# A change to a kernel

A Trainium2 kernel in raw Bass. Each change is traced through the code before it is run; then its result is given, and at the end why.

## The inputs

From the reference program:

~~~python
kernel_name = 'mk_flamingo_gated_d2_seqx_r8_421dc9'
~~~

The reference program's inputs, by name, type and shape:

~~~text
x: float32 [4, 256, 256]
ctx_1024: float32 [4, 256, 128]
mask_BxS2_bf1: bool [4, 256]
g_xattn: float32 [2]
g_ffn: float32 [2]
L0_xattn_in_proj_w: float32 [256, 128]
L0_xattn_conv_w: float32 [256, 1, 4]
L0_xattn_conv_b: float32 [256]
L0_xattn_x_proj_w: float32 [40, 256]
L0_xattn_dt_proj_w: float32 [256, 8]
L0_xattn_dt_proj_b: float32 [256]
L0_xattn_A_log: float32 [256, 16]
L0_xattn_D: float32 [256]
L0_ffn_gate_w: float32 [64, 256]
L0_ffn_wg: float32 [64, 256, 96]
L0_ffn_wu: float32 [64, 256, 96]
L0_ffn_wd: float32 [64, 96, 256]
L1_xattn_Wq: float32 [256, 2048]
L1_xattn_Wk: float32 [128, 1024]
L1_xattn_Wv: float32 [128, 1024]
L1_xattn_Wo: float32 [2048, 256]
L1_ffn_w1: float32 [1024, 256]
L1_ffn_b1: float32 [1024]
L1_ffn_ln_g: float32 [1024]
L1_ffn_ln_b: float32 [1024]
L1_ffn_w2: float32 [256, 1024]
L1_ffn_b2: float32 [256]
~~~

## The kernel

This version passes the check below. Parts that the changes do not touch are left out, as marked.

~~~python
from contextlib import ExitStack
import concourse.bass as bass
from concourse import mybir
ALU = mybir.AluOpType
ACT = mybir.ActivationFunctionType
AX = mybir.AxisListType
F32 = mybir.dt.float32
F32R = mybir.dt.float32r
BF16 = mybir.dt.bfloat16
I32 = mybir.dt.int32
U32 = mybir.dt.uint32
U8 = mybir.dt.uint8
P = 128
class Chain:
    def __init__(self, engine, sem):
        self.engine, self.sem, self.base, self.n = engine, sem, 0, 0
# ... lines 17 to 19 left out
    def wait(self, back=0):
# ... lines 21 to 24 left out
B, L, H, DM = 4, 256, 256, 128
NT = B * L // P
NS, NCONV, DTR = 16, 4, 8
DT = H // P
E, K, CAP, I = 64, 8, 64, 96
# ... lines 30 to 35 left out
GROUP = 4
RING = 4
NG = E // GROUP
# ... lines 39 to 41 left out
def build_program(nc, t, out):
    with ExitStack() as ctx:
# ... lines 44 to 48 left out
        ps = ctx.enter_context(nc.psum_tensor("ps", [P, 8, 512], F32))
        xrows = nc.dram_tensor("token_rows", (B * L + 1, ROW), F32, kind="Internal").ap()
        eout = nc.dram_tensor("expert_out", (SLOTS + 1, H), F32, kind="Internal").ap()
        ident = sb("ident", [P, P])
# ... lines 53 to 55 left out
        through = sb("through", [P, P], BF16)
# ... lines 57 to 70 left out
        idx_x = sb("idx_x", [P, NG * 2], I32)
# ... lines 72 to 86 left out
        share = ebuf[:, 6 * H:8 * H].rearrange("p (c e) -> p c e", c=NT)
# ... lines 88 to 130 left out
        mqk, nvo, folded = [], [], []
        for pair, name in ((mqk, "mqk"), (nvo, "nvo")):
# ... lines 133 to 136 left out
        mqk = [m[:].rearrange("p n (a b) -> p n a b", a=2) for m in mqk]
        with ExitStack() as high_scope:
            eo_hi = sb("eo_hi", [P, 2, 2, H], F32R, high_scope)
        w1T = sb("w1T", [P, 2, FI], BF16)
        with ExitStack() as low_scope:
            eo_lo = sb("eo_lo", [P, 2, 2, H], F32R, low_scope)
# ... lines 143 to 148 left out
        results = [xn[:, 4:6, :], xn[:, 6:8, :], pexp[:].rearrange("p (q n) e -> p q (n e)", q=2)]
# ... lines 150 to 171 left out
        slot_tok = spent[:, 1536:1536 + NG * 2]
        slot_share = spent[:, 1568:1568 + 2 * RING].rearrange("p (s q) -> p s q", s=RING)
# ... lines 174 to 182 left out
        def gate_up_slot(g):
            if g == NG - 1:
# ... lines 185 to 192 left out
        G = sb("G", [P, 2, K, H])
# ... lines 194 to 201 left out
        qT = [sb(f"qT{k}", [P, 2, L], F32R) for k in range(2)]
# ... lines 203 to 220 left out
        xnT3 = [sb(f"xnT3_{k}", [P, 2, 2, L], F32R) for k in range(2)]
# ... lines 222 to 270 left out
        d_eo = [sem(f"d_eo{k}") for k in range(3)]
# ... lines 272 to 274 left out
        wabs_ready, summed, wtern_ready = sem("wabs_ready"), sem("summed"), sem("wtern_ready")
        wternT_in_psum, wternT_ready, mask_ready = sem("wternT_in_psum"), sem("wternT_ready"), sem("mask_ready")
        xeT_in_psum, xeT_ready, gu_done = sem("xeT_in_psum"), sem("xeT_ready"), sem("gu_done")
        sg_ready, hg_ready, turned_h = sem("sg_ready"), sem("hg_ready"), sem("turned_h")
        hT_ready, down_done, eo_ready = sem("hT_ready"), sem("down_done"), sem("eo_ready")
        d_gath = [[sem(f"d_gath{cc}{half}") for half in range(2)] for cc in range(2)]
        eo_hi_ready, eo_lo_ready = sem("eo_hi_ready"), sem("eo_lo_ready")
        combined, ve3_ready, rstd3_ready = sem("combined"), sem("ve3_ready"), sem("rstd3_ready")
        xn3_ready, xnT3_in_psum, xnT3_hi, xnT3_ready = (sem("xn3_ready"), sem("xnT3_in_psum"), sem("xnT3_hi"),
                                                        sem("xnT3_ready"))
        c_hi, c_ready, rows_ready = sem("c_hi"), sem("c_ready"), sem("rows_ready")
        q_done, q_hi, q_ready = sem("q_done"), sem("q_hi"), sem("q_ready")
# ... lines 287 to 289 left out
        av_done, o_hi, o_ready, o_added = sem("av_done"), sem("o_hi"), sem("o_ready"), sem("o_added")
        x3_ready = sem("x3_ready")
        f_var = [sem("f_var0"), sem("f_var1")]
        f_root = [sem("f_root0"), sem("f_root1")]
        f_q, f_qT_in_psum, f_qT, f_h_done = sem("f_q"), sem("f_qT_in_psum"), sem("f_qT"), sem("f_h_done")
        f_h, f_silu, f_hn, f_scaled = sem("f_h"), sem("f_silu"), sem("f_hn"), sem("f_scaled")
        f_act = sem("f_act")
        f_hq, f_hqT_in_psum, f_hqT, f_y, f_out = (sem("f_hq"), sem("f_hqT_in_psum"), sem("f_hqT"), sem("f_y"),
                                                  sem("f_out"))
        f_mean = sem("f_mean")
        f_front, f_back = sem("f_front"), sem("f_back")
        f_gated, f_rest, f_last = sem("f_gated"), sem("f_rest"), sem("f_last")
        comb_steps, ln_steps = sem("comb_steps"), sem("ln_steps")
        def feeds(slot):
            return [(f, slot - NH * (f + 1)) for f in range(B - 1) if 0 <= slot - NH * (f + 1) <= 27]
        block = ctx.enter_context(nc.Block())
        def wait_count(engine, s, n):
            if not isinstance(n, int) or n > 0:
# ... lines 308 to 313 stand in the diff
        def _(sp_):
            dma = sp_.dma_start
            dma(ctx_tm[:], t["ctx_1024"].rearrange("b (c p) d -> p (b c) d", p=P)).then_inc(d_ctx, 16)
            with nc.allow_non_contiguous_dma(reason="a few hundred values"):
                dma(win[:], t["L0_xattn_in_proj_w"].rearrange("(t p) d -> p t d", p=P)).then_inc(d_win, 16)
                dma(convw[:], t["L0_xattn_conv_w"].rearrange("(t p) a k -> p t (a k)", p=P)).then_inc(d_win, 16)
                dma(xpw[:], t["L0_xattn_x_proj_w"]).then_inc(d_small, 16)
                dma(dtw[:], t["L0_xattn_dt_proj_w"].rearrange("(t p) r -> p t r", p=P)).then_inc(d_small, 16)
                dma(gw_nat[:], t["L0_ffn_gate_w"]).then_inc(d_small, 16)
                dma(convb[:], t["L0_xattn_conv_b"].rearrange("(t p) -> p t", p=P)).then_inc(d_small, 16)
                dma(dtb[:], t["L0_xattn_dt_proj_b"].rearrange("(t p) -> p t", p=P)).then_inc(d_small, 16)
                dma(dskip[:], t["L0_xattn_D"].rearrange("(t p) -> p t", p=P)).then_inc(d_small, 16)
                dma(alog[:], t["L0_xattn_A_log"].rearrange("(t p) n -> p t n", p=P)).then_inc(d_small, 16)
                dma(gates[:, 0:2], t["g_xattn"].partition_broadcast(P)).then_inc(d_small, 16)
                dma(gates[:, 2:4], t["g_ffn"].partition_broadcast(P)).then_inc(d_small, 16)
            dma(x[:], t["x"].rearrange("b (c p) h -> p (b c) h", p=P)).then_inc(d_x, 16)
            dma(mk8[:].rearrange("p b l -> p (b l)"),
                t["mask"].rearrange("b l -> (b l)").partition_broadcast(P)).then_inc(d_mask, 16)
            sp_.wait_ge(zeros_ready, 1)
            dma(xrows[B * L:B * L + 1], zeros[:]).then_inc(d_zero, 16)
            dma(eout[SLOTS:SLOTS + 1], zeros[:, 0:H]).then_inc(d_zero, 16)
            def gate_up_load(g):
                slot = gate_up_slot(g)
                if g == RING:
                    sp_.wait_ge(wqT_in_psum, NKV)
                elif RING < g < NG - 1:
                    sp_.wait_ge(gu_done, g - RING + (g > 2 * RING))
# ... lines 341 to 344 left out
            def down_load(g):
                slot = g % RING if g < NG - 1 else RING
                if RING <= g < NG - 1:
                    sp_.wait_ge(down_done, g - RING + 1)
# ... lines 349 to 353 left out
            sp_.wait_ge(d_zero, 32)
            sp_.wait_ge(dt_ready, 2)
            sp_.wait_ge(dtlow_ready, 3)
            sp_.wait_ge(mask_ready, 1)
            dma(wk, t["L1_xattn_Wk"]).then_inc(d_kv, 16)
            dma(wvv, t["L1_xattn_Wv"]).then_inc(d_kv, 16)
            for j in range(2):
                dma(wq[:, :, j, :], t["L1_xattn_Wq"][P * j:P * j + P, :].rearrange("p (g n) -> p g n", g=NKV))\
                    .then_inc(d_qo, 16)
            dma(wo[:], t["L1_xattn_Wo"].rearrange("(h p) n -> p h n", p=P)).then_inc(d_qo, 16)
            gate_up_load(NG - 1)
            down_load(NG - 1)
            for hb in range(2):
                sp_.wait_ge(xn_ready, 4 * hb + 4)
                dma(xrows[512 * hb:512 * hb + 512, 0:H].rearrange("(c p) h -> p c h", p=P),
                    xn[:, 4 * hb:4 * hb + 4, :]).then_inc(d_rows, 16)
                sp_.wait_ge(chosen_ready, 2 * hb + 2)
                dma(xrows[512 * hb:512 * hb + 512, H:].rearrange("(c p) e -> p c e", p=P),
                    share[:, 4 * hb:4 * hb + 4, :]).then_inc(d_rows, 16)
            sp_.wait_ge(mn_done, NKV)
            sp_.wait_ge(d_ffn, 48)
# ... lines 375 to 381 stand in the diff
            for g in range(NG + 2):
                if g < RING:
                    gate_up_load(g + RING + 1)
                elif RING < g < NG - 1 - RING:
                    gate_up_load(g + RING)
                if 0 <= g - 2 < NG - 1 - RING:
                    down_load(g - 2 + RING)
                if g > 1:
                    put(g - 2)
            sp_.wait_ge(down_done, NG)
            sp_.wait_ge(combined, 2)
            for dst, name in ((b1v, "L1_ffn_b1"), (lng, "L1_ffn_ln_g"), (lnb, "L1_ffn_ln_b"), (b2v, "L1_ffn_b2")):
                dma(dst, t[name].partition_broadcast(P)).then_inc(d_kv, 16)
            out_rows = out.rearrange("b (c p) h -> b p c h", p=P)
            for b in range(B):
                if b + 1 < B:
                    sp_.wait_ge(f_out, b + 1)
                    dma(out_rows[b], yb).then_inc(d_out, 16)
            for k in range(2):
                sp_.wait_ge(f_out, B + k)
                dma(out_rows[B - 1][:, k], yb[:, k]).then_inc(d_out, 16)
            sp_.wait_ge(d_out, 16 * B + 16)
            for k in range(3):
                sp_.wait_ge(d_eo[k], 16 * ((NG + 2 - k) // 3))
            sp_.wait_ge(d_zero, 32)
        @block.gpsimd
        def _(pool):
            chain = Chain(pool, pool_steps)
            nc.gpsimd.memset(ident[:], 0.0).then_inc(pool_steps, 1)
# ... lines 411 to 415 left out
            chain.link(nc.gpsimd.affine_select(out=ident[:], in_=ident[:], compare_op=ALU.not_equal, fill=1.0, base=0,
                                               pattern=[[-1, P]], channel_multiplier=1))
            nc.gpsimd.tensor_copy(identb[:], ident[:]).then_inc(consts_ready, 1)
# ... lines 419 to 444 left out
            def normal_rows(c):
                pool.wait_ge(rstd_ready, 2)
                nc.gpsimd.tensor_scalar(xn[:, c, :], x[:, c, :], mv[:, c, 0:1], rstd[:, c:c + 1],
                                        ALU.subtract, ALU.mult).then_inc(xn_ready, 1)
# ... lines 449 to 476 left out
            def take_rows(g):
                if g >= RING:
                    pool.wait_ge(hg_ready, g - RING + 1)
# ... lines 480 to 490 left out
            for g in range(RING, NG):
                take_rows(g)
            def gather(b, cc, k):
                if cc == 0 and k == 0:
# ... lines 495 to 497 left out
                col = K * (2 * b + cc) + k
                nc.gpsimd.indirect_dma_start(
                    G[:, cc, k, :], None, eout,
                    bass.IndirectOffsetOnAxis(ap=idx_g[:, col:col + 1], axis=0),
                    bounds_check=SLOTS, oob_is_err=False).then_inc(d_gath[cc][2 * k // K], 16)
# ... lines 503 to 536 left out
            for k in range(3):
                pool.wait_ge(d_eo[k], 16 * ((NG + 2 - k) // 3))
# ... lines 539 to 585 left out
        def _(act):
# ... lines 587 to 589 left out
            for k in range(2):
                act.wait_ge(ctxT_in_psum, k + 1)
                A(ctxT[:, 2 * k:2 * k + 2, PAD:], bank(k).rearrange("p (b l) -> p b l", b=2), ACT.Copy)\
                    .then_inc(ctxT_ready, 1)
            act.wait_ge(winT_in_psum, 1)
            A(winT[:, 1, 0, :], bank(4)[:, 0:P], ACT.Copy).then_inc(winT_ready, 1)
            act.wait_ge(winT_in_psum, 2)
            A(winT[:, 0], bank(5).rearrange("p (k e) -> p k e", k=NCONV), ACT.Copy).then_inc(winT_ready, 1)
            act.wait_ge(d_small, 144)
            def gate_rows(hb):
                for c in range(4 * hb, 4 * hb + 4):
                    A(sz[:, c, :], x[:, c, :], ACT.Silu, scale=rstd[:, c:c + 1], bias=nmr[:, c:c + 1])
# ... lines 602 to 612 left out
            for rows in (slice(64, 128), slice(0, 32)):
                A(split[rows, :], xdbl[rows, :], ACT.Copy).then_inc(split_high, 1)
            A(tg[:], gates[:], ACT.Tanh).then_inc(tg_ready, 1)
            A(amat[:], alog[:], ACT.Exp).then_inc(tg_ready, 1)
            for d in range(DT):
# ... lines 618 to 620 left out
                A(sp[2 * d + 1][:], sp[2 * d][:], ACT.Exp, scale=-1.0).then_inc(sp_exp, 1)
# ... lines 622 to 627 left out
            def decay(hb, m, j):
# ... lines 629 to 632 left out
                A(bank(d).rearrange("p (b l) -> p b l", b=2)[:, :, 1:],
                  dtv[:, d, 512 * hb:512 * hb + 512].rearrange("p (b l) -> p b l", b=2)[:, :, 1:],
                  ACT.Exp, scale=amat[:, d, bass.ds(2 * m + j // 2, 1)]).then_inc(da_ready, 1)
            def copy_b(hb, m, k):
                act.wait_ge(b_spread, 16 * hb + 2 * m + k + 1)
                wait_count(act, pool_dbu, 32 * hb + 2 * (2 * m + k) - 2)
                A(brow[:, k, :], bank(4), ACT.Copy).then_inc(b_copied, 1)
# ... lines 640 to 644 left out
            def rows_turned(hb, k):
                act.wait_ge(xnT_in_psum, 2 * hb + k + 1)
                A(dtv[:, k, 512 * hb:512 * hb + 512], bank(6 + k if hb else 5), ACT.Copy).then_inc(xnT_ready, 1)
# ... lines 648 to 650 left out
            def take_folded(n):
                g, k = n % NKV, 1 - n // NKV
                act.wait_ge(mn_done, n + 1)
                A((mqk, nvo)[k][0][:, 2 * g:2 * g + 2].rearrange("p a b c -> p (a b c)" if k == 0 else "p a b -> p (a b)"),
                  bank((n + 2) % 4), ACT.Copy)
                A(folded[k][:, 2 * g:2 * g + 2].rearrange("p a b -> p (a b)"), bank((n + 2) % 4), ACT.Copy)\
# ... lines 657 to 674 left out
            for n, k in enumerate((2, 3, 0, 1)):
                act.wait_ge(kvT_in_psum, n + 1)
                dst = (wkT, wvT)[k // 2]
                A(dst[:, 4 * (k % 2):4 * (k % 2) + 4, :].rearrange("p a b -> p (a b)"), bank(k), ACT.Copy)\
# ... lines 679 to 687 left out
            def turned_wq(g):
# ... lines 689 to 691 left out
                A(wqT[:, g % 2].rearrange("p a b -> p (a b)"), bank(6 + g % 2), ACT.Copy).then_inc(wqT_ready, 1)
            turned_wq(0)
            for g in range(NKV):
                if g + 1 < NKV:
                    turned_wq(g + 1)
                if g == 1:
                    act.wait_ge(idx_in_psum, 1)
                    act.wait_ge(cum_read, 2)
                    A(pos, counts, ACT.Copy).then_inc(pos_ready, 1)
# ... lines 701 to 703 left out
            def turn(g):
                act.wait_ge(xeT_in_psum, g + 1)
                wait_count(act, gu_done, g - 1)
                A(xeT[:, g % 2].rearrange("p q k c -> p (q k c)"), bank(g % 2), ACT.Copy).then_inc(xeT_ready, 1)
            def gate(g):
                act.wait_ge(gu_done, g + 1)
                wait_count(act, hg_ready, g - 1)
                A(sg[:, g % 2], bank(2 + g % 2)[:, 0:4 * I].rearrange("p (q i) -> p q i", q=2)[:, :, 0:I], ACT.Silu)\
                    .then_inc(sg_ready, 1)
            def turned_rows(g):
                act.wait_ge(turned_h, g + 1)
                wait_count(act, down_done, g - 1)
                A(hT[:, g % 2, :], ps[0:I, 6, 0:2 * P], ACT.Copy).then_inc(hT_ready, 1)
            def take_out(g):
                act.wait_ge(down_done, g + 1)
                act.wait_ge(hg_ready, g + 1)
                wait_count(act, d_eo[g % 3], 16 * (g // 3))
                wait_count(act, eo_lo_ready, g - 1)
                for q in range(2):
                    last = A(results[g % 3][:, q, :], ps[:, 4 + g % 2, H * q:H * q + H], ACT.Copy,
                             scale=slot_share[:, g % RING, q:q + 1])
                last.then_inc(eo_ready, 1)
# ... lines 726 to 731 stand in the diff
            for g in range(NG):
                if g + 2 < NG:
                    turn(g + 2)
                if g + 1 < NG:
                    gate(g + 1)
# ... lines 737 to 743 stand in the diff
                dst = w1T[:, k, :] if k < 2 else w2T[:, 4 * k - 8:4 * k - 4, :].rearrange("p a b -> p (a b)")
                A(dst, bank((k + 1) % 4).bitcast(BF16), ACT.Copy).then_inc(wternT_ready, 1)
            def context_high(b):
                wait_count(act, s_done, NH * (b - 1))
                A(cT[0][:, b % 2], ctxT[:, b, PAD:], ACT.Copy).then_inc(c_hi, 1)
            def context_rows(b):
# ... lines 750 to 762 stand in the diff
                wait_count(act, p_ready, i - 1)
                for tt in range(2):
                    last = A(pr[:, h % 2, tt, :], sneg[:, h % 2, tt, :], ACT.Exp, scale=-1.0,
                             bias=smin[:, h % 2, tt:tt + 1], accum_out=psum_[:, h % 2, tt:tt + 1])
                last.then_inc(p_exp, 1)
            def turned_p(b, h):
                i = NH * b + h
                act.wait_ge(pT_in_psum, i + 1)
                wait_count(act, av_done, i - 1)
                A(pT[:, h % 2].rearrange("p a b -> p (a b)"), bank(4), ACT.Copy).then_inc(pT_ready, 1)
            def o_high(b, h):
                i = NH * b + h
                act.wait_ge(av_done, i + 1)
                wait_count(act, o_added, i - 1)
                A(oT[0][:, h % 2], bank(3 + 2 * (h % 2))[:, 0:L], ACT.Copy).then_inc(o_hi, 1)
            def preload(at, function):
                A(spare_act[:, at:at + 1], mhalf[:, 0:1], function)
            def turned(f):
                act.wait_ge(f_qT_in_psum, f + 1)
                A(xqT, bank(2).bitcast(BF16)[:, 0:2 * H], ACT.Copy).then_inc(f_qT, 1)
            def silu(f, k):
                act.wait_ge(f_h, 2 * f + k + 1)
                wait_count(act, f_act, 6 * f)
                A(tanhs[k], hbuf[:, k, :], ACT.Tanh, scale=0.5).then_inc(f_silu, 1)
            def gelu(f, k):
                act.wait_ge(f_gated, 2 * f + k + 1)
                A(hbuf[:, k, :], hbuf[:, k, :], ACT.Gelu, scale=0.5, accum_out=fsum[:, k:k + 1]).then_inc(f_act, 1)
# ... lines 790 to 798 left out
            def turned_hidden(f, k):
                act.wait_ge(f_hqT_in_psum, 2 * f + k + 1)
                A(hqT[:, FI * k:FI * k + FI], bank(7 - 5 * k).bitcast(BF16), ACT.Copy).then_inc(f_hqT, 1)
            def tail_turned(k):
                act.wait_ge(f_qT_in_psum, B + k)
                A(xqT[:, H * k:H * k + H], bank(k).bitcast(BF16)[:, 0:H], ACT.Copy).then_inc(f_qT, 1)
            def tail_tanh(k, n):
                act.wait_ge(f_h, 2 * B - 2 + 2 * k + n + 1)
                act.wait_ge(f_act, 6 * B - 6)
                A(tanhs[k][:, 512 * n:512 * n + 512], hbuf[:, k, 512 * n:512 * n + 512], ACT.Tanh, scale=0.5)\
                    .then_inc(f_silu, 1)
            def tail_gelu(k, n):
                act.wait_ge(f_gated, 2 * B - 2 + 2 * k + n + 1)
                part = hbuf[:, k, 512 * n:512 * n + 512]
                A(part, part, ACT.Gelu, scale=0.5, accum_out=fhalf[:, k, n:n + 1]).then_inc(f_act, 1)
            def tail_deviation(k):
                act.wait_ge(f_mean, B + k)
                act.wait_ge(f_act, 6 * B - 6 + 3 * k + 2)
                A(squared, hbuf[:, k, :], ACT.Square, bias=fmean[:, k:k + 1], accum_out=fdev[:, k:k + 1])\
                    .then_inc(f_act, 1)
            def tail_squares(k):
                act.wait_ge(f_hn, 2 * B - 2 + k + 1)
                act.wait_ge(f_act, 6 * B + k)
                A(squared, hbuf[:, k, :], ACT.Square, accum_out=fsq[:, k:k + 1]).then_inc(f_act, 1)
            def tail_rounded(n):
                act.wait_ge(f_scaled, 2 * B - 2 + n + 1)
                A(hq[:, 512 * n:512 * n + 512], hbuf[:, 0, 512 * n:512 * n + 512], ACT.Copy, bias=-MAGIC)\
                    .then_inc(f_hq, 1)
            def tail_turned_hidden(n):
                act.wait_ge(f_hqT_in_psum, 2 * B - 2 + n + 1)
# ... lines 829 to 837 stand in the diff
                if 3 <= slot < NH * B + 3:
                    turned_p((slot - 3) // NH, (slot - 3) % NH)
                if b + 1 < B:
                    if h == 13:
                        context_high(b + 1)
                for f, at in feeds(slot):
                    if at == 9 and f < B - 2:
                        turned(f)
                    if at == (12 if f < B - 2 else 10):
                        silu(f, 1)
                    if at == 12 and f == B - 2:
                        gelu(f, 0)
                        gelu(f, 1)
                    if at == 18 and f < B - 2:
                        squares(f, 1)
                    if at == 22 and f < B - 2:
                        turned_hidden(f, 0)
                    if at == (22 if f < B - 2 else 20):
# ... lines 856 to 875 left out
                if b + 1 < B:
                    if h == 13:
                        norm_high(b + 1)
                    if h == 14:
                        context_rows(b + 1)
# ... lines 881 to 911 left out
        def _(pe):
            pe.wait_ge(consts_ready, 1)
            pe.wait_ge(d_ctx, 16)
            for k in range(2):
                for j in range(4):
                    last = pe.transpose(ps[:, k, P * j:P * j + P], ctx_tm[:, 4 * k + j, :], ident[:])
                last.then_inc(ctxT_in_psum, 1)
            pe.wait_ge(d_win, 32)
            pe.transpose(ps[:, 4, 0:P], win[:, 1, :], ident[:]).then_inc(winT_in_psum, 1)
            pe.wait_ge(zeros_ready, 3)
            for k in range(NCONV):
                last = pe.transpose(ps[:, 5, P * k:P * k + P], wink[:, 0, k, :], ident[:])
# ... lines 924 to 938 left out
            for d in range(DT):
                pe.transpose(ps[:, 4, n_x * d:n_x * d + n_x], xpw[:, P * d:P * d + P], ident[0:n_x, 0:n_x])
            for d in range(DT):
                pe.transpose(ps[0:DTR, 5, P * d:P * d + P], dtw[:, d, :], ident[:])
            for d in range(2):
                last = pe.transpose(ps[:, 6, E * d:E * d + E], gw_nat[:, P * d:P * d + P], ident[0:E, 0:E])
# ... lines 945 to 970 left out
            def add_pair(hb, m, k):
                if hb and isinstance(m, int) and m + k == 0:
                    pe.wait_ge(y_read, 1)
                for j in (2 * k, 2 * k + 1):
                    i = 32 * hb + 4 * m + j
                    pe.wait_ge(hc_ready, i + 1)
                    pe.matmul(bank(2 + j % 2), ident[:], hc[:, j % 2, :], start=(isinstance(m, int) and m + k == 0),
                              stop=(isinstance(m, int) and m + k == NS // 2)).then_inc(y_added, 1)
            def turn_out(hb, b):
# ... lines 980 to 986 left out
                for lt in range(2):
                    for d in range(DT):
                        last = pe.transpose(ps[:, 4 + b if hb else 5, H * lt + P * d:H * lt + P * d + P],
                                            u[:, d, 512 * hb + L * b + P * lt:512 * hb + L * b + P * lt + P], ident[:])
                last.then_inc(yT_ready, 1)
            def turn_normal(hb, k):
# ... lines 993 to 995 left out
                for c in (2 * k, 2 * k + 1):
                    pe.wait_ge(xn_ready, 4 * hb + c + 1)
                    for d in range(2):
                        last = pe.transpose(ps[:, 6 + k if hb else 5, H * (c % 2) + P * d:H * (c % 2) + P * d + P],
                                            xn[:, 4 * hb + c, P * d:P * d + P], ident[:])
# ... lines 1001 to 1044 left out
            def turn_kv(k):
                src = (wk, wvv)[k // 2]
                for j in range(4):
                    at = P * (4 * (k % 2) + j)
                    last = pe.transpose(ps[:, k, P * j:P * j + P], src[:, at:at + P], ident[:])
# ... lines 1050 to 1108 left out
            def turn_wq(g):
                if g > 1:
                    pe.wait_ge(wqT_ready, g - 1)
                for hh in range(2):
                    for j in range(2):
                        last = pe.transpose(ps[:, 6 + g % 2, L * hh + P * j:L * hh + P * j + P],
                                            wq[:, g, j, P * hh:P * hh + P], ident[:])
# ... lines 1116 to 1131 left out
            def turn_rows(g):
                pe.wait_ge(d_xe[g % RING], 32 * (g // RING + 1))
                wait_count(pe, xeT_ready, g - 1)
                for q in range(2):
                    for k in range(2):
                        last = pe.transpose(ps[:, g % 2, 2 * P * q + P * k:2 * P * q + P * k + P],
                                            xe[:, g % RING, q, k:H:2], ident[:])
                last.then_inc(xeT_in_psum, 1)
            def gate_up(g):
# ... lines 1141 to 1146 left out
                wait_count(pe, hg_ready, g - 1)
# ... lines 1148 to 1156 left out
            def turn_h(g):
                pe.wait_ge(hg_ready, g + 1)
                wait_count(pe, hT_ready, g)
                for q in range(2):
                    last = pe.transpose(ps[0:I, 6, P * q:P * q + P], hg[:, g % 2, q, :], ident[:])
                last.then_inc(turned_h, 1)
            def down(g):
                slot = g % RING if g < NG - 1 else RING
                if RING <= g < NG - 1:
                    pe.wait_ge(down_landed[slot][0], down_landed[slot][1] + 16 * (g // RING))
                pe.wait_ge(hT_ready, g + 1)
                wait_count(pe, eo_ready, g - 1)
                for q in range(2):
                    for e in range(2):
                        last = pe.matmul(ps[CAP * e:CAP * e + CAP, 4 + g % 2, H * q:H * q + H],
                                         hT[:, g % 2, P * q + CAP * e:P * q + CAP * e + CAP],
                                         down_weights(slot)[0:I, 2 * q + e, :], start=True, stop=True)
                last.then_inc(down_done, 1)
            pe.wait_ge(mn_copied, 2 * NKV)
# ... lines 1176 to 1181 stand in the diff
                                             (eo_hi, eo_lo)[n][:, g % 2, q, :], start=(g + q + tt + n == 0),
                                             stop=(g == NG - 1 and q + tt + n == 3))
                last.then_inc(summed, 1)
            def turn_ternary(k):
                if k % 2 == 0:
                    pe.wait_ge(wtern_ready, k // 2 + 1)
                src = wtern[k // 2]
                for j in range(8):
                    if k < 2:
                        part, at = src[:, H * j + P * k:H * j + P * k + P], P * j
                    else:
                        part = src[:, FI * (j % 2) + P * (4 * (k - 2) + j // 2):][:, 0:P]
                        at = H * (j // 2) + P * (j % 2)
                    last = pe.transpose(bank((k + 1) % 4).bitcast(BF16)[:, at:at + P], part, identb[:])
                last.then_inc(wternT_in_psum, 1)
            pe.wait_ge(idx_x_ready, 2)
            turn_rows(0)
            gate_up(0)
            for g in range(NG + 3):
                if g + 1 < NG:
                    turn_rows(g + 1)
                if 0 < g < NG:
                    gate_up(g)
                if g == 0:
                    pe.wait_ge(wabs_ready, 1)
                    pe.matmul(ps[:, 7, 0:2], ones[:], wabs[:], start=True, stop=True).then_inc(summed, 1)
                if 1 <= g < NG + 1:
# ... lines 1209 to 1220 stand in the diff
                return pe.matmul(o, lhs[1], rhs[0], start=False, stop=stop)
# ... lines 1222 to 1244 stand in the diff
                i = NH * b + h
                pe.wait_ge(q_ready, i + 1)
                if h == 0:
                    pe.wait_ge(c_ready, b + 1)
                wait_count(pe, s_masked, i)
                for tt in range(2):
                    last = mm3(ps[:, 1, L * tt:L * tt + L],
                               [q[:, h % 2, P * tt:P * tt + P] for q in qT], [v[:, b % 2] for v in cT], True, True)
                last.then_inc(s_done, 1)
            def turn_p(b, h):
                i = NH * b + h
                pe.wait_ge(p_ready, i + 1)
                wait_count(pe, pT_ready, i)
                for st in range(2):
                    for tt in range(2):
                        last = pe.transpose(ps[:, 4, L * st + P * tt:L * st + P * tt + P],
                                            pn[:, h % 2, tt, P * st:P * st + P], ident[:])
                last.then_inc(pT_in_psum, 1)
# ... lines 1263 to 1272 left out
            def project(b, h):
# ... lines 1274 to 1277 left out
                for tt in range(2):
                    last = mm3(ps[:, 6, H * tt:H * tt + H], [v[:, h % 2, P * tt:P * tt + P] for v in oT],
# ... lines 1280 to 1315 left out
            def tail_turn_in(k):
                pe.wait_ge(f_q, B + k)
                pe.wait_ge((q_ready, s_masked)[k], NH * B)
# ... lines 1319 to 1399 left out
        def _(dve):
# ... lines 1401 to 1410 left out
            def taps(hb, between):
                dve.wait_ge(conv_done, hb + 1)
                found = bank(2 + hb).rearrange("p (b l) -> p b l", b=2)
                total = du[:, 1, 512 * hb:512 * hb + 512].rearrange("p (b l) -> p b l", b=2)
                chain.link(V.tensor_scalar(total, found, convw[:, 1, PAD:PAD + 1], None, ALU.mult))
                between()
                for k in range(PAD - 1, 0, -1):
                    back = PAD - k
                    chain.link(V.scalar_tensor_tensor(total[:, :, back:], found[:, :, 0:L - back], convw[:, 1, k:k + 1],
                                                      total[:, :, back:], ALU.mult, ALU.add))
                V.scalar_tensor_tensor(total[:, :, PAD:], found[:, :, 0:L - PAD], convw[:, 1, 0:1],
# ... lines 1422 to 1457 left out
            chain.link(V.tensor_tensor(rest[64:128, :], xdbl[64:128, :], split[64:128, :], ALU.subtract))
            chain.link(V.tensor_copy(split[64:128, :], rest[64:128, :]))
            chain.link(V.tensor_tensor(rest[96:128, :], rest[96:128, :], split[96:128, :], ALU.subtract))
# ... lines 1461 to 1466 left out
            for d in range(DT):
                dve.wait_ge(sp_u, d + 1)
                chain.step(V.scalar_tensor_tensor(sp[2 * d + 1][:], sp[2 * d][:], -1.0, sp[2 * d + 1][:],
                                                  ALU.add, ALU.subtract))
            chain.wait()
            for d in range(DT):
                dve.wait_ge(sp_ln, d + 1)
                chain.link(V.tensor_tensor(dtv[:, d], dtv[:, d], sp[2 * d + 1][:], ALU.subtract))
# ... lines 1475 to 1524 left out
            def lower_logits(hb):
# ... lines 1526 to 1528 left out
                V.tensor_tensor(lsub[:], logits, nmax[:].unsqueeze(2).to_broadcast([P, 4, E]), ALU.subtract)\
# ... lines 1530 to 1540 left out
            def shares(hb):
# ... lines 1542 to 1544 left out
                V.tensor_tensor(share[:, half, :], pexp[:, half, :], wtop[:].unsqueeze(2).to_broadcast([P, 4, E]),
                                ALU.mult).then_inc(chosen_ready, 1)
            def cum_out(hb):
# ... lines 1548 to 1551 left out
                chain.link(V.tensor_scalar(eights, whole, 3.5, 8 * MAGIC, ALU.subtract, ALU.add))
                V.tensor_scalar(counts[:, half, :], whole, CAP + 2.0, None, ALU.min)
                V.scalar_tensor_tensor(below[:, half, :], eights, 8 * MAGIC, whole, ALU.subtract, ALU.subtract)\
# ... lines 1555 to 1565 left out
            def picks_of_slots():
                V.memset(none_b, 0.0)
                V.tensor_reduce(own_pick, ident[:].rearrange("p (b e) -> p e b", e=16), AX.X, ALU.add)
                V.tensor_reduce(pair_pick, ident[:].rearrange("p (b j e) -> p j b e", b=8, j=8), AX.XY, ALU.add)
                V.memset(owned.rearrange("p (q k) -> p q k", q=4)[:, :, 0:1], 0.0)
                chain.link(V.tensor_reduce(slot_pick.rearrange("p (e b) -> p e b", e=2),
                                           ident[:].rearrange("p (b j e) -> p e b j", b=8, j=8), AX.X, ALU.add))
                each = slot_pick.rearrange("p (e b) -> p e b", e=2)
                chain.step(V.tensor_tensor(last_pick.rearrange("p (e b) -> p e b", e=2),
                                           each[:, :, 7:8].to_broadcast([P, 2, 8]), each, ALU.subtract))
# ... lines 1576 to 1633 left out
            for c in range(4, NT):
                V.tensor_scalar(xn[:, c, :], x[:, c, :], mv[:, c, 0:1], rstd[:, c:c + 1],
                                ALU.subtract, ALU.mult).then_inc(xn_ready, 1)
# ... lines 1637 to 1673 left out
            def weight_scales():
                dve.wait_ge(summed, 1)
                chain.link(V.tensor_scalar(wmean[:], ps[:, 7, 0:2], 1.0 / (H * FI), 1e-5, ALU.mult, ALU.max))
                chain.link(V.reciprocal(wscale[:], wmean[:]))
            def ternary(k, step):
# ... lines 1679 to 1682 left out
                if step == 1:
                    chain.step(V.tensor_scalar(flat, flat, MAGIC, 1.0, ALU.subtract, ALU.min))
                if step == 2:
                    V.tensor_scalar(wtern[k], flat, -1.0, None, ALU.max).then_inc(wtern_ready, 1)
            def folded_low(k):
                dve.wait_ge(mn_copied, 2 * NKV)
                span = slice(NH // 2 * (k % 2), NH // 2 * (k % 2) + NH // 2)
                high, low = (d[:, span].rearrange("p a b c -> p (a b c)" if k < 2 else "p a b -> p (a b)")
                             for d in (mqk, nvo)[k // 2])
                full = folded[k // 2][:, span].rearrange("p a b -> p (a b)")
                V.tensor_tensor(low, full, high.bitcast(F32), ALU.subtract).then_inc(mn_low, 1)
            def gated(g):
                dve.wait_ge(sg_ready, g + 1)
                wait_count(dve, turned_h, g - 1)
                up = bank(2 + g % 2)[:, 0:4 * I].rearrange("p (q i) -> p q i", q=2)[:, :, I:2 * I]
                V.tensor_tensor(hg[:, g % 2], sg[:, g % 2], up, ALU.mult).then_inc(hg_ready, 1)
            def slot_shares(g):
                dve.wait_ge(d_xe[g % RING], 32 * (g // RING + 1))
                for e in range(2):
                    rows = slice(CAP * e, CAP * e + CAP)
                    at = 2 * ROW * (g % RING) + H + GROUP * g + e
                    chain.step(V.tensor_copy(slot_share[rows, g % RING, :], xe_flat[rows, at:at + ROW + 3:ROW + 2]))
            def placed(g):
                wait_count(dve, summed, g)
                dve.wait_ge(idx_x_ready, 2)
                for q in range(2):
# ... lines 1709 to 1714 stand in the diff
                    .then_inc(eo_lo_ready, 1)
            weight_sums()
            dve.wait_ge(d_rows, 64)
            dve.wait_ge(consts_ready, 6)
            for g in range(2):
                slot_shares(g)
                gated(g)
            for g in range(NG):
                if g + 2 < NG:
                    slot_shares(g + 2)
                if g > 0:
                    low_out(g - 1)
                if g + 2 < NG:
                    gated(g + 2)
                if g == 0:
                    weight_scales()
                    choice_ids()
                if g == 1:
                    choice_slots()
                if 2 <= g < NT:
                    slots_of(g)
                if g == NT:
                    choice_indices()
                if 7 < g < 11:
                    for n in (2 * g - 16, 2 * g - 15):
                        ternary(n // 3, n % 3)
                if 2 < g < 5:
                    folded_low(g - 3)
# ... lines 1743 to 1749 stand in the diff
                at = 8 * (b - 1) + 4 * cc
                wide, into, plus = ((2, 0, 4), (2, 2, 6), (2, 0, 2), (1, 0, 1))[k]
                for half in range(2):
                    if k < 2:
                        dve.wait_ge(d_gath[cc][half], 8 * K * b)
                if k > 1:
                    dve.wait_ge(comb_steps, at + k)
                V.tensor_tensor(G[:, cc, into:into + wide, :], G[:, cc, into:into + wide, :],
                                G[:, cc, plus:plus + wide, :], ALU.add).then_inc(comb_steps, 1)
            def add_experts(b, cc):
                c = 2 * b + cc
                if b == 0:
                    dve.wait_ge(summed, NG + 1)
                    found = ps[:, 7, H * cc:H * cc + H]
                else:
                    dve.wait_ge(comb_steps, 8 * (b - 1) + 4 * cc + 4)
                    found = G[:, cc, 0, :]
                V.scalar_tensor_tensor(x[:, c, :], found, tg[:, 2:3], x[:, c, :], ALU.mult, ALU.add)\
                    .then_inc(combined, 1)
                dve.wait_ge(combined, c + 1)
                V.bn_stats(stats[:, cc, :], x[:, c, :]).then_inc(ln_steps, 1)
                dve.wait_ge(ln_steps, 2 * c + 1)
                hold(1)
                V.bn_aggr(mv[:, cc, :], stats[:, cc, :]).then_inc(ln_steps, 1)
                if cc == 1:
                    dve.wait_ge(ln_steps, 4 * b + 4)
                    V.tensor_scalar(ve3[:], mv[:, 0:2, 1], EPS, None, ALU.add)\
                        .then_inc(ve3_ready, 1)
            def norm3(b):
                dve.wait_ge(rstd3_ready, b + 1)
# ... lines 1780 to 1786 stand in the diff
                last.then_inc(xn3_ready, 1)
            def low(dst, src, hi, s):
                V.tensor_tensor(dst, src, hi.bitcast(F32), ALU.subtract).then_inc(s, 1)
            def context_low(b):
# ... lines 1791 to 1797 stand in the diff
            def q_low(b, h):
# ... lines 1799 to 1805 stand in the diff
                wait_count(dve, p_exp, i - 1)
                hold(0)
                for tt in range(2):
                    last = V.tensor_tensor_reduce(sneg[:, h % 2, tt, :], ps[:, 1, L * tt:L * tt + L], mbias[:, b, :],
                                                  -(DH ** -0.5), 3e38, ALU.add, ALU.min,
                                                  accum_out=smin[:, h % 2, tt:tt + 1])
                last.then_inc(s_masked, 1)
            def inverse(b, h):
                i = NH * b + h
                dve.wait_ge(p_exp, i + 1)
                wait_count(dve, p_ready, i - 1)
                V.reciprocal(pinv[:, h % 2, :], psum_[:, h % 2, :]).then_inc(p_inv, 1)
            def o_low(b, h):
                i = NH * b + h
                dve.wait_ge(o_hi, i + 1)
                wait_count(dve, o_added, i - 1)
                low(oT[1][:, h % 2], bank(3 + 2 * (h % 2))[:, 0:L], oT[0][:, h % 2], o_ready)
            def add_attention(b):
# ... lines 1824 to 1869 left out
            def front_norm(f):
                step, sync = steps_of(f_front, 13, f, 4)
                for k in range(2):
                    step(V.tensor_scalar(xf[:, k, :], x[:, 2 * f + k, :], mv[:, 2 + k, 0:1], None, ALU.subtract))
                sync()
                step(V.tensor_reduce(famax[:, 0, :], xf, AX.X, ALU.max, apply_absolute_value=True))
            def front_round(f):
# ... lines 1877 to 1884 left out
                V.tensor_scalar(xq, xf.rearrange("p a h -> p (a h)"), MAGIC, None, ALU.subtract).then_inc(f_q, 1)
# ... lines 1886 to 1925 left out
            def scale_round(f, k):
# ... lines 1927 to 1930 left out
                V.tensor_scalar(hq[:, FI * k:FI * k + FI], hbuf[:, k, :], MAGIC, None, ALU.subtract)\
# ... lines 1932 to 1969 left out
            def tail_norm(k):
                step, sync = tail_steps(0)
                step(V.tensor_scalar(xf[:, k, :], x[:, 2 * B - 2 + k, :], mv[:, 2 + k, 0:1], None, ALU.subtract))
# ... lines 1973 to 1975 left out
            def tail_round(k):
# ... lines 1977 to 1983 left out
                V.tensor_scalar(xq[:, H * k:H * k + H], xf[:, k, :], MAGIC, None, ALU.subtract).then_inc(f_q, 1)
# ... lines 1985 to 2036 left out
            def tail_whole(n):
                dve.wait_ge(f_scaled, 2 * B + n + 1)
                V.tensor_scalar(hq[:, FI + 512 * n:FI + 512 * n + 512], hbuf[:, 1, 512 * n:512 * n + 512], MAGIC, None,
                                ALU.subtract).then_inc(f_last, 1)
# ... lines 2041 to 2056 left out
            for cc in range(2):
                add_experts(0, cc)
# ... lines 2059 to 2207 left out
def kernel(**inputs):
# ... lines 2209 to 2223 left out
    return r.results[0]["out_0"]
~~~

## The check

Each version is built for the chip and then run in the instruction-level simulator with its race detector on. The run must end, and the outputs must be finite and agree with the reference within bounds. A version can fail by a data race, a semaphore race, a deadlock, NaN or inf, wrong values, a read of memory that it has not written, or a refusal by the build. The simulator fills memory that was never written with NaN and refuses most reads of bytes that still belong to an earlier tile. The race detector takes semaphore waits and drains, with what follows from them, as order. Queue order serves between TensorE's matmuls and transposes, except in the row-tile case below; on another engine it does not order a compute instruction's write after an earlier compute instruction's read, whatever the distance. It also counts as data races, when nothing orders them, two engines on one PSUM bank and 32-partition quadrant, reads included; two matmuls from different row tiles of one tiling mode into one bank and quadrant; and two Pool instructions in which different Q7 cores both read or both write the same 16 partitions, the cores being counted from each operand's start partition. A wait on an engine's compute instruction covers its earlier compute instructions. Most reads of SBUF or PSUM bytes last written under another tensor's name are refused, padding included.

## Change 1, to the kernel above

~~~diff
--- before.py
+++ after.py
@@ -308,6 +308,10 @@
                 engine.wait_ge(s, n)
         def bank(k):
             return ps[:, k, :]
+        def norm_out(b, j):
+            return ps[:, 2 + j, 0:L] if b == 0 else ps[:, 2, L * j:L * j + L]
+        def query_out(i):
+            return ps[:, 5 if i == 1 else 0, 0:L]
         def cols(ap, a, b):
             return ap[:, a:b]
         @block.sync
@@ -375,7 +379,7 @@
             dma(w1, t["L1_ffn_w1"].rearrange("(c p) h -> p c h", p=P)).then_inc(d_ffn, 16)
             dma(w2, t["L1_ffn_w2"].rearrange("(c p) n -> p c n", p=P)).then_inc(d_ffn, 16)
             def put(g):
-                sp_.wait_ge(eo_ready, g + 1)
+                sp_.wait_ge(eo_ready, g + 1 if g < NG - 1 else NG + 1)
                 dma(eout[2 * P * g:2 * P * g + 2 * P].rearrange("(q p) h -> p q h", p=P), results[g % 3])\
                     .then_inc(d_eo[g % 3], 16)
             gate_up_load(RING)
@@ -726,6 +730,17 @@
                 act.wait_ge(eo_ready, g + 1)
                 wait_count(act, summed, g)
                 A(eo_hi[:, g % 2], results[g % 3], ACT.Copy).then_inc(eo_hi_ready, 1)
+            def take_out_last():
+                g = NG - 1
+                act.wait_ge(down_done, NG)
+                act.wait_ge(hg_ready, NG)
+                act.wait_ge(d_eo[g % 3], 16 * (g // 3))
+                act.wait_ge(eo_lo_ready, g - 1)
+                act.wait_ge(summed, g)
+                for q in range(2):
+                    found, share = ps[:, 4 + g % 2, H * q:H * q + H], slot_share[:, g % RING, q:q + 1]
+                    A(results[g % 3][:, q, :], found, ACT.Copy, scale=share).then_inc(eo_ready, 1)
+                    A(eo_hi[:, g % 2, q, :], found, ACT.Copy, scale=share).then_inc(eo_hi_ready, 1)
             turn(0)
             turn(1)
             gate(0)
@@ -737,7 +752,7 @@
                 turned_rows(g)
                 if g > 0:
                     take_out(g - 1)
-            take_out(NG - 1)
+            take_out_last()
             for k in (0, 2, 1, 3):
                 act.wait_ge(summed, NG + k % 2)
                 act.wait_ge(wternT_in_psum, k + 1)
@@ -750,13 +765,18 @@
                 wait_count(act, av_done, NH * (b - 1))
                 A(cS[:, b % 2], ctx_tm[:, 2 * b:2 * b + 2, :], ACT.Copy, scale=alive[:, b:b + 1]).then_inc(rows_ready, 1)
             def norm_high(b):
-                act.wait_ge(xnT3_in_psum, b + 1)
+                if b == 0:
+                    for j in range(2):
+                        act.wait_ge(xnT3_in_psum, j + 1)
+                        A(xnT3[0][:, 0, j, :], norm_out(0, j), ACT.Copy).then_inc(xnT3_hi, 1)
+                    return
+                act.wait_ge(xnT3_in_psum, b + 2)
                 A(xnT3[0][:, b % 2].rearrange("p a b -> p (a b)"), bank(2), ACT.Copy).then_inc(xnT3_hi, 1)
             def q_high(b, h):
                 i = NH * b + h
                 act.wait_ge(q_done, i + 1)
                 wait_count(act, s_done, i - 1)
-                A(qT[0][:, h % 2], bank(0)[:, 0:L], ACT.Copy).then_inc(q_hi, 1)
+                A(qT[0][:, h % 2], query_out(i), ACT.Copy).then_inc(q_hi, 1)
             def exps(b, h):
                 i = NH * b + h
                 act.wait_ge(s_masked, i + 1)
@@ -829,9 +849,9 @@
                 A(hqT[:, 512 * n:512 * n + 512], bank(5 - 3 * n).bitcast(BF16)[:, 0:512], ACT.Copy).then_inc(f_hqT, 1)
             preload(0, ACT.Exp)
             context_high(0)
-            context_rows(0)
             norm_high(0)
             q_high(0, 0)
+            context_rows(0)
             q_high(0, 1)
             for slot in range(NH * B + 5):
                 b, h = divmod(slot, NH)
@@ -1176,6 +1196,8 @@
             def combine(g):
                 pe.wait_ge(eo_lo_ready, g + 1)
                 for q in range(2):
+                    if g == NG - 1 and q == 1:
+                        pe.wait_ge(eo_lo_ready, NG + 1)
                     for tt in range(2):
                         for n in range(2):
                             last = pe.matmul(ps[:, 7, H * tt:H * tt + H], place[:, g % 2, q, P * tt:P * tt + P],
@@ -1209,12 +1231,15 @@
                     turn_h(g - 1)
                 if g > NG:
                     turn_ternary(g - NG - 1)
+                if g == NG + 2:
+                    turn_ternary(2)
                 if 1 < g < NG + 2:
                     down(g - 2)
                 if g > 2:
                     combine(g - 3)
-            for k in range(2, 4):
-                turn_ternary(k)
+            turn_ternary(3)
+            for k in range(24):
+                pe.transpose(ps[:, 4 + k % 2, 0:P], ident[:], ident[:])
             def mm3(o, lhs, rhs, start, stop):
                 pe.matmul(o, lhs[0], rhs[0], start=start, stop=False)
                 pe.matmul(o, lhs[0], rhs[1], start=False, stop=False)
@@ -1222,23 +1247,27 @@
             def turn_xn3(b):
                 pe.wait_ge(xn3_ready, b + 1)
                 if b == 0:
-                    pe.wait_ge(wternT_ready, 4)
+                    pe.wait_ge(wternT_ready, 3)
                 elif b > 1:
                     pe.wait_ge(f_h, 2 * (b - 1))
                 for j in range(2):
                     for cc in range(2):
-                        last = pe.transpose(ps[:, 2, L * j + P * cc:L * j + P * cc + P],
+                        last = pe.transpose(norm_out(b, j)[:, P * cc:P * cc + P],
                                             xn[:, cc, P * j:P * j + P], ident[:])
-                last.then_inc(xnT3_in_psum, 1)
+                    if b == 0 or j == 1:
+                        last.then_inc(xnT3_in_psum, 1)
             def queries(b, h):
                 i = NH * b + h
-                if h == 0:
-                    pe.wait_ge(xnT3_ready, b + 1)
+                if h == 0 and b > 0:
+                    pe.wait_ge(xnT3_ready, b + 2)
                 if b == 0 and h == 0:
                     pe.wait_ge(mn_low, 4)
-                wait_count(pe, q_ready, i)
+                    pe.wait_ge(wternT_ready, 4)
+                wait_count(pe, q_ready, (0, 0, 1)[i] if i < 3 else i)
                 for j in range(2):
-                    last = mm3(ps[:, 0, 0:L], [m[:, h, j, :] for m in mqk],
+                    if i == 0:
+                        pe.wait_ge(xnT3_ready, j + 1)
+                    last = mm3(query_out(i), [m[:, h, j, :] for m in mqk],
                                [v[:, b % 2, j, :] for v in xnT3], j == 0, j == 1)
                 last.then_inc(q_done, 1)
             def scores(b, h):
@@ -1709,6 +1738,12 @@
                     col = 2 * g + q
                     chain.step(V.tensor_scalar(place[:, g % 2, q, :], iota_tok, slot_tok[:, col:col + 1], None,
                                                ALU.is_equal))
+            def low_out_last(q):
+                g = NG - 1
+                dve.wait_ge(eo_ready, NG + q)
+                dve.wait_ge(eo_hi_ready, NG + q)
+                V.tensor_tensor(eo_lo[:, g % 2, q, :], results[g % 3][:, q, :], eo_hi[:, g % 2, q, :].bitcast(F32),
+                                ALU.subtract).then_inc(eo_lo_ready, 1)
             def low_out(g):
                 dve.wait_ge(eo_hi_ready, g + 1)
                 V.tensor_tensor(eo_lo[:, g % 2], results[g % 3], eo_hi[:, g % 2].bitcast(F32), ALU.subtract)\
@@ -1743,7 +1778,8 @@
                 if 10 < g < 13:
                     folded_low(g - 9)
                 placed(g)
-            low_out(NG - 1)
+            for q in range(2):
+                low_out_last(q)
             def hold(at):
                 V.memset(spare[:, at:at + 1], 0.0)
             def add_choices(b, cc, k):
@@ -1780,7 +1816,7 @@
                 if b == 0:
                     dve.wait_ge(d_rows, 64)
                 else:
-                    dve.wait_ge(xnT3_in_psum, b)
+                    dve.wait_ge(xnT3_in_psum, b + 1)
                 for cc in range(2):
                     last = V.tensor_scalar(xn[:, cc, :], x[:, 2 * b + cc, :], mv[:, cc, 0:1], rstd3[:, cc:cc + 1],
                                            ALU.subtract, ALU.mult)
@@ -1791,7 +1827,12 @@
                 dve.wait_ge(c_hi, b + 1)
                 low(cT[1][:, b % 2], ctxT[:, b, PAD:], cT[0][:, b % 2], c_ready)
             def norm_low(b):
-                dve.wait_ge(xnT3_hi, b + 1)
+                if b == 0:
+                    for j in range(2):
+                        dve.wait_ge(xnT3_hi, j + 1)
+                        low(xnT3[1][:, 0, j, :], norm_out(0, j), xnT3[0][:, 0, j, :], xnT3_ready)
+                    return
+                dve.wait_ge(xnT3_hi, b + 2)
                 low(xnT3[1][:, b % 2].rearrange("p a b -> p (a b)"), bank(2),
                     xnT3[0][:, b % 2].rearrange("p a b -> p (a b)"),
                     xnT3_ready)
@@ -1799,7 +1840,7 @@
                 i = NH * b + h
                 dve.wait_ge(q_hi, i + 1)
                 wait_count(dve, s_done, i - 1)
-                low(qT[1][:, h % 2], bank(0)[:, 0:L], qT[0][:, h % 2], q_ready)
+                low(qT[1][:, h % 2], query_out(i), qT[0][:, h % 2], q_ready)
             def masked(b, h):
                 i = NH * b + h
                 dve.wait_ge(s_done, i + 1)
~~~

### Trace

1. The hunks in order.
- New helpers: `norm_out` (banks 2 and 3 for b=0, otherwise bank 2) and `query_out` (bank 5 for i=1, otherwise bank 0).
- `put(15)` waits for `eo_ready` 17.
- New `take_out_last` on ScalarE: two halves, two increments each of `eo_ready` and `eo_hi_ready`; it replaces `take_out(15)`.
- `norm_high` and `q_high` use the helpers; the `xnT3_*` counts shift.
- `context_rows(0)` moves behind `q_high(0, 0)`.
- `combine(15)` gets a second wait. `turn_ternary(2)` moves ahead of `combine(15)`. 24 transposes are added in banks 4 and 5.
- `turn_xn3` and `queries` get new waits and banks.
- DVE: `low_out_last`, `norm3`, `norm_low`, `q_low`.

2. Counts of the last group, with NG = 64/4 = 16. `take_out(0..14)` leaves `eo_ready` = `eo_hi_ready` = 15. The new function raises each to 16 (q=0) and 17 (q=1). `low_out_last(q)` waits for 16+q on both, so q=0 sees its own half of `results[0]` and `eo_hi[:, 1, 0]`. `eo_lo_ready` is 15 after `low_out(14)`, then 16 and 17. `combine(15)` waits for 16 before q=0 and 17 before q=1. `put(15)` waits for 17, both halves. `down(15)` waits for `eo_ready` 14, reached earlier. Every count agrees, and each semaphore has one incrementing engine.

3. Are the buffers that `take_out_last` overwrites free? `results[15 % 3]` is slot 0, last put at g=12; `d_eo[0]` ≥ 80 covers the puts 0, 3, 6, 9, 12. DVE's read of it in `low_out(12)` is covered by `eo_lo_ready` ≥ 14. `eo_hi[:, 1]` was read by `low_out(13)` (count 14) and by `combine(13)`: `summed` has one increment from the scale matmul plus 14 combines = 15, the awaited value. `eo_lo[:, 1]` on DVE is ordered through `eo_hi_ready`, which follows that same wait on ScalarE. All are covered.

4. Do the values change? Formerly `eo_hi` was a rounded copy of `results`, now a rounded copy of the same PSUM value times the same scale. The fp32 product is the same, and the low part is still `results` minus `eo_hi`. Both reads are fp32 from bank 5 into SBUF, legal on ScalarE. The local `share` shadows the outer name only inside that function.

5. Can the earlier `turn_ternary(2)` collide in bank (2+1)%4 = 3? Group 15 used bank 3 for gate and up, read by `gate(15)` and `gated(15)`. `turn_h(15)` at loop g=16 waits for `hg_ready` 16, which follows DVE's read and, through `sg_ready`, ScalarE's. The transposes come at g=18. Its `wtern_ready` 2 comes from DVE at g=10, long before. Bank 3 is free.

6. What does ScalarE then do in order 0, 2, 1, 3? Copy 2 waits for `summed` 16 and `wternT_in_psum` 3, and can now run before `combine(15)`. It writes `w2T[:, 0:4]`, 4×256×2 = 2048 bytes. If `w2T` takes the place of `eo_lo`, as `w1T` does of `eo_hi`, that is `eo_lo[:, 0]`, last read by `combine(14)`; `summed` 16 is 1+15, so that combine is done. `combine(15)` reads `eo_lo[:, 1]`. The allocation of `w2T` is in lines left out, so this rests on the printed scope and the matching k%2 wait. Copies 1 and 3 wait for 17, after the last reader.

7. Is there a cycle? `combine(15)` needs ScalarE's `take_out_last` and DVE's `low_out_last`; `take_out_last` needs `summed` 15 and `down_done` 16, both issued by g=17. The copies come later on ScalarE and nothing in `combine(15)` needs them. `turn_ternary(1)` and `(2)` wait only for DVE. No cycle appears.

8. The 24 transposes write banks 4 and 5. ScalarE read bank 4 in `take_out(14)` and bank 5 in `take_out_last`. TensorE has by then passed `eo_lo_ready` 17, which follows `eo_hi_ready` 17, after every one of those reads. `ident` is fp32 to fp32 PSUM, and nothing reads the result. Later users are TensorE writes; the Trainium skill's PSUM page says MATMULs complete in program order, so those land after.

9. `turn_xn3(0)` writes banks 2 and 3 after `wternT_ready` 3. The first three copies are k = 0, 2, 1, from banks 1, 3, 2, so both banks are drained. Bank 0, holding k=3, is written by `queries(0, 0)`, which waits for 4. The PSUM page makes two engines on one bank and quadrant an error, reads included. Here ScalarE reads bank 2 after count 1 while TensorE writes bank 3; DVE reads bank 2 after `xnT3_hi` 1 while ScalarE reads bank 3. No two share a bank.

10. The shifted counts. For b=0 there are two increments each of `xnT3_in_psum`, `xnT3_hi` and `xnT3_ready`; b=1 makes 3, b=3 makes 5. `norm_high` and `norm_low` wait for b+2: 3 and 5. `norm3(1)` waits for 2, meaning both halves of b=0 have been transposed out of `xn`; `norm3(3)` waits for 4, after b=2. `queries` at b=1 waits for 3. `queries(0, 0)` waits for 1 before j=0 and 2 before j=1, so each half, high and low, is written first. `turn_xn3(1)` rewrites bank 2 behind that wait for 2.

11. Query banks. i=0 is in bank 0; i=1 is in bank 5 with no `q_ready` wait, whose previous readers closed in step 8. i=2 rewrites bank 0 and waits for `q_ready` 1, the reader of i=0. i=3 waits for 3, the reader of i=2. Attention output for h=1 also lands in bank 5 (`bank(3 + 2 * (h % 2))`); `scores(0, 1)` waits for `q_ready` 2 first, and the output follows from those scores, so both reads of bank 5 are over. Bank 3 for h=0 is behind `xnT3_ready` 2.

12. Moving `context_rows(0)`: `q_high(0, 0)` waits for `q_done` 1, which needs `xnT3_ready`, `mn_low` and `wternT_ready`, none of them downstream of `rows_ready` in printed lines. No hang shows.

13. The forecast is a pass. The riskiest access is copy 2 into `w2T[:, 0:4]` while `combine(15)` may still run; `act.wait_ge(summed, NG + k % 2)` closes it. The remaining doubt is unseen users of the shifted semaphores and the placement of `w2T`.

Verdict before the run: it passes the check (chance of passing: 86 in 100).

### Result

The version passed the check. It also gave the right result on a Trainium2 chip.

## Why change 1 passed

A near version failed with a data race:

~~~text
PsumBankConflict: PSUM bank conflict (core 0): Activation READ(ps) and the earlier PE WRITE(ps) both use PSUM bank 2, partitions 0-31, and nothing orders them: the earlier instruction is PE instruction #851 and engine Activation is only synchronized with PE instructions through #849.
Prior Instruction I-3730 :  PE Matmult out=[dt.float32@ps_set+1408:[[4096, 128], [1, 128]]] in=[dt.float32@ident_set:[[128, 128], [1, 128]], dt.float32@xn_set+384:[[2048, 128], [1, 128]]] start_tensor_calc=True stop_tensor_calc=True is_transpose=True tile_size=(128, 128) tile_position=(0, 0)  update:S[xnT3_in_psum]++1
[cut]
~~~

From that version to this one:

~~~diff
--- before.py
+++ after.py
@@ -309,4 +309,6 @@
         def bank(k):
             return ps[:, k, :]
+        def norm_out(b, j):
+            return ps[:, 2 + j, 0:L] if b == 0 else ps[:, 2, L * j:L * j + L]
         def query_out(i):
             return ps[:, 5 if i == 1 else 0, 0:L]
@@ -767,5 +769,5 @@
                     for j in range(2):
                         act.wait_ge(xnT3_in_psum, j + 1)
-                        A(xnT3[0][:, 0, j, :], ps[:, 2, L * j:L * j + L], ACT.Copy).then_inc(xnT3_hi, 1)
+                        A(xnT3[0][:, 0, j, :], norm_out(0, j), ACT.Copy).then_inc(xnT3_hi, 1)
                     return
                 act.wait_ge(xnT3_in_psum, b + 2)
@@ -1251,5 +1253,5 @@
                 for j in range(2):
                     for cc in range(2):
-                        last = pe.transpose(ps[:, 2, L * j + P * cc:L * j + P * cc + P],
+                        last = pe.transpose(norm_out(b, j)[:, P * cc:P * cc + P],
                                             xn[:, cc, P * j:P * j + P], ident[:])
                     if b == 0 or j == 1:
@@ -1829,5 +1831,5 @@
                     for j in range(2):
                         dve.wait_ge(xnT3_hi, j + 1)
-                        low(xnT3[1][:, 0, j, :], ps[:, 2, L * j:L * j + L], xnT3[0][:, 0, j, :], xnT3_ready)
+                        low(xnT3[1][:, 0, j, :], norm_out(0, j), xnT3[0][:, 0, j, :], xnT3_ready)
                     return
                 dve.wait_ge(xnT3_hi, b + 2)
~~~

The easiest place to break is the first normalised block. `turn_xn3(0)` now increments `xnT3_in_psum` after each half, so ScalarE may read half 0 while TensorE still transposes half 1. No wait separates these two accesses. What keeps them apart is the bank: `norm_out` returns `ps[:, 2 + j, 0:L] if b == 0`, so half 0 lies in bank 2 and half 1 in bank 3.

The near version wrote and read `ps[:, 2, L * j:L * j + L]`. Its message names the PE write at `ps_set+1408`. With 512 columns a bank, that is 1024 + 256 + 128: bank 2, j = 1, cc = 1. Activation was synchronised through PE #849, while this write is #851, two instructions later. That fits a read after the first `xnT3_in_psum` increment. The columns differ, yet the pair conflicts.

The deciding rule stands in the message and in the Trainium skill's PSUM page: two engines on one bank and 32-partition quadrant need an order, even at different addresses. The bank split also parts DVE's read of half 0 in `norm_low` from ScalarE's read of half 1. Bank 3 itself is free, because `pe.wait_ge(wternT_ready, 3)` follows the copies out of banks 1, 3 and 2.

The trace in hindsight. The forecast was right. Step 9 decided it: it sets ScalarE against TensorE, and DVE against ScalarE, on banks 2 and 3 and checks that both banks are drained; the first of these pairs is exactly where the near version failed.

Step 7 is false in one detail: "`turn_ternary(1)` and `(2)` wait only for DVE". Under `if k % 2 == 0`, `turn_ternary(1)` has no wait at all; only `(2)` waits, for `wtern_ready` 2. The finding of no cycle stands.

Step 6 rested on the left-out allocation of `w2T`, and step 12 on printed lines alone. The passing run settles for the simulator that neither this placement nor the shifted counts break the check; the chip run gave the right result.

To carry over. When one completion signal over a PSUM tile is split so that another engine starts on the first half early, check that the halves lie in different banks or 32-partition quadrants, since disjoint columns of one bank and quadrant still conflict. Check too that the added bank's earlier readers have finished.
